# First expert of the soft-MoE phase: a deeper hidden-layer lead on TensorE with a borrowed PSUM bank, and the engine order around its start

A Trainium2 kernel in raw Bass, reviewed for correctness before it was run.

## The reference

~~~python
import numpy as np
import jax
import jax.numpy as jnp
def _softmax(x, axis=-1):
    return jax.nn.softmax(x, axis=axis)
def _gelu(x):
    return jax.nn.gelu(x, approximate=True)
def _silu(x):
    return jax.nn.silu(x)
def _sigmoid(x):
    return jax.nn.sigmoid(x)
def _layernorm(x, axis=-1, eps=1e-05):
    m = jnp.mean(x, axis=axis, keepdims=True)
    v = jnp.var(x, axis=axis, keepdims=True)
    return (x - m) / jnp.sqrt(v + eps)
def _scatter_add(tgt, idx, src, axis=0):
    return tgt.at[idx].add(src)
def _segment_sum(src, seg, n):
    return jax.ops.segment_sum(src, seg, n)
kernel_name = 'mk_sandwich_d1_jaxref_r4_ac2704'
def setup_inputs(seed: int=0):
    np.random.seed(seed)
    _w = jnp.asarray
    def _L0_attn_setup():
        import jax, jax.numpy as jnp
        import numpy as np
        DIM = 256
        HEADS = 16
        EPS = 1e-12
        key = jax.random.key(seed)
        ks = jax.random.split(key, 6)
        b, n, dim, h = (2, 512, DIM, HEADS)
        x = jax.random.normal(ks[0], (b, n, dim), dtype=jnp.float32)
        w_qkv = jax.random.normal(ks[1], (3 * dim, dim), dtype=jnp.float32) / np.sqrt(dim)
        w_out = jax.random.normal(ks[2], (dim, dim), dtype=jnp.float32) / np.sqrt(dim)
        b_out = jax.random.normal(ks[3], (dim,), dtype=jnp.float32) * 0.02
        norm_g = jnp.ones((1, h, 1, 1), dtype=jnp.float32)
        norm_b = jnp.zeros((1, h, 1, 1), dtype=jnp.float32)
        return {'x': x, 'w_qkv': w_qkv, 'w_out': w_out, 'b_out': b_out, 'norm_g': norm_g, 'norm_b': norm_b}
    _L0_attn_in = _L0_attn_setup()
    def _L0_ffn_setup():
        import jax, jax.numpy as jnp
        import numpy as np
        B, SEQ, DIM = (2, 1024, 256)
        E, S = (8, 128)
        HID = 4 * DIM
        SCALE = DIM ** 0.5
        def rmsnorm(x, gamma):
            n = jnp.linalg.norm(x, axis=-1, keepdims=True)
            return x / jnp.maximum(n, 1e-12) * SCALE * gamma
        key = jax.random.key(seed)
        ks = jax.random.split(key, 4)
        w_init = lambda k, shape: jax.random.normal(k, shape, dtype=jnp.float32) * 0.02
        return {'x': jax.random.normal(ks[0], (B, SEQ, DIM), dtype=jnp.float32), 'norm_gamma': jnp.ones((DIM,), jnp.float32), 'slot_norm_gamma': jnp.ones((DIM,), jnp.float32), 'slot_embeds': jax.random.normal(ks[1], (E, S, DIM), dtype=jnp.float32), 'w1': w_init(ks[2], (E, DIM, HID)), 'b1': jnp.zeros((E, HID), jnp.float32), 'w2': w_init(ks[3], (E, HID, DIM)), 'b2': jnp.zeros((E, DIM), jnp.float32)}
    _L0_ffn_in = _L0_ffn_setup()
    _d = {'L0_attn_x': _L0_attn_in['x'], 'L0_attn_w_qkv': _L0_attn_in['w_qkv'], 'L0_attn_w_out': _L0_attn_in['w_out'], 'L0_attn_b_out': _L0_attn_in['b_out'], 'L0_attn_norm_g': _L0_attn_in['norm_g'], 'L0_attn_norm_b': _L0_attn_in['norm_b'], 'L0_ffn_norm_gamma': _L0_ffn_in['norm_gamma'], 'L0_ffn_slot_norm_gamma': _L0_ffn_in['slot_norm_gamma'], 'L0_ffn_slot_embeds': _L0_ffn_in['slot_embeds'], 'L0_ffn_w1': _L0_ffn_in['w1'], 'L0_ffn_b1': _L0_ffn_in['b1'], 'L0_ffn_w2': _L0_ffn_in['w2'], 'L0_ffn_b2': _L0_ffn_in['b2']}
    _x0 = _d['L0_attn_x']
    _d['L0_attn_x'] = jax.random.normal(jax.random.fold_in(jax.random.key(seed), 1), (8, 512, 256), dtype=_x0.dtype)
    del _x0
    return _d
def reference(L0_attn_x, L0_attn_w_qkv, L0_attn_w_out, L0_attn_b_out, L0_attn_norm_g, L0_attn_norm_b, L0_ffn_norm_gamma, L0_ffn_slot_norm_gamma, L0_ffn_slot_embeds, L0_ffn_w1, L0_ffn_b1, L0_ffn_w2, L0_ffn_b2):
    def _L0_attn_ref(x, w_qkv, w_out, b_out, norm_g, norm_b):
        import jax, jax.numpy as jnp
        import numpy as np
        DIM = 256
        HEADS = 16
        EPS = 1e-12
        b, n, dim = x.shape
        h = HEADS
        d = dim // h
        qkv = jnp.einsum('bnm,om->bno', x, w_qkv)
        qkv = qkv.reshape(b, n, 3, h, d)
        q, k, v = [jnp.transpose(qkv[:, :, i], (0, 2, 1, 3)) for i in range(3)]
        dots = jnp.einsum('bhid,bhjd->bhij', q, k)
        norm = jnp.sqrt(jnp.sum(dots * dots, axis=-1, keepdims=True))
        attn = dots / jnp.maximum(norm, EPS) * norm_g + norm_b
        out = jnp.einsum('bhij,bhjd->bhid', attn, v)
        out = jnp.transpose(out, (0, 2, 1, 3)).reshape(b, n, dim)
        return jnp.einsum('bnm,om->bno', out, w_out) + b_out
    def _L0_ffn_ref(x, norm_gamma, slot_norm_gamma, slot_embeds, w1, b1, w2, b2):
        import jax, jax.numpy as jnp
        import numpy as np
        B, SEQ, DIM = (2, 1024, 256)
        E, S = (8, 128)
        HID = 4 * DIM
        SCALE = DIM ** 0.5
        def rmsnorm(x, gamma):
            n = jnp.linalg.norm(x, axis=-1, keepdims=True)
            return x / jnp.maximum(n, 1e-12) * SCALE * gamma
        xn = rmsnorm(x, norm_gamma)
        sn = rmsnorm(slot_embeds, slot_norm_gamma)
        logits = jnp.einsum('bnd,esd->bnes', xn, sn)
        dispatch = jax.nn.softmax(logits, axis=1)
        b, n, e, s = logits.shape
        combine = jax.nn.softmax(logits.reshape(b, n, e * s), axis=-1)
        slots = jnp.einsum('bnd,bnes->besd', xn, dispatch)
        h = jnp.einsum('besd,edh->besh', slots, w1) + b1[None, :, None, :]
        h = jax.nn.gelu(h, approximate=False)
        eo = jnp.einsum('besh,ehd->besd', h, w2) + b2[None, :, None, :]
        eo = eo.reshape(b, e * s, DIM)
        out = jnp.einsum('bmd,bnm->bnd', eo, combine)
        return out
    x = L0_attn_x
    x = x + _layernorm(_L0_attn_ref(_layernorm(x, axis=-1), L0_attn_w_qkv, L0_attn_w_out, L0_attn_b_out, L0_attn_norm_g, L0_attn_norm_b), axis=-1)
    x = x + _layernorm(_L0_ffn_ref(_layernorm(x, axis=-1), L0_ffn_norm_gamma, L0_ffn_slot_norm_gamma, L0_ffn_slot_embeds, L0_ffn_w1, L0_ffn_b1, L0_ffn_w2, L0_ffn_b2), axis=-1)
    return x
_drawn_inputs = setup_inputs
def setup_inputs(seed=0):
    import zlib
    import numpy as np
    out = dict(_drawn_inputs(seed))
    spreads = {'L0_attn_norm_g': (1.0, 0.2),
     'L0_attn_norm_b': (0.0, 0.1),
     'L0_ffn_norm_gamma': (1.0, 0.2),
     'L0_ffn_slot_norm_gamma': (1.0, 0.2),
     'L0_ffn_b1': (0.0, 0.1),
     'L0_ffn_b2': (0.0, 0.1)}
    factors = {'L0_attn_b_out': 4.533}
    for name, (base, spread) in spreads.items():
        noise = np.random.default_rng([zlib.crc32(name.encode()), seed]).standard_normal(out[name].shape)
        drawn = base * np.exp(spread * noise) if base else spread * noise
        out[name] = jnp.asarray(drawn.astype(out[name].dtype))
    for name, factor in factors.items():
        out[name] = (out[name] * factor).astype(out[name].dtype)
    return out
~~~

## The kernel before

This version passed the check below.

Parts that the change does not touch are left out, as marked.

~~~python
from contextlib import ExitStack
import concourse.bass as bass
from concourse import mybir
from concourse.bass import ds
F32 = mybir.dt.float32
F32R = mybir.dt.float32r
ALU = mybir.AluOpType
ACT = mybir.ActivationFunctionType
AX = mybir.AxisListType
def attention_then_soft_moe(nc, x, wqkv_t, wout_t, bout, norm_g, norm_b, gamma, slot_gamma,
                            slots_in, w1, b1, w2, b2, identity, head_mask, head_pick, out):
    P = 128
    B, N, D = x.shape
    E, _, HID = w1.shape
    S = slots_in.shape[1]
    NT = N // P
    KD = D // P
    KH = HID // P
    HALVES = 2
    EH = E // HALVES
    BH = B // HALVES
    HALF = BH * S
    DZ = D + 2
    HPT = head_pick.shape[1]
    RING = 4
    XRING = 4
    LN_EPS = 1e-5
    NORM_EPS = 1e-12
    ROOT_D = float(D) ** 0.5
    PASSES = [(0, 0), (0, 1), (1, 0)]
    assert S == P and N == 512 and D == 256 and B == 8 and E == 8 and HALF == 512
    x2_dram = nc.dram_tensor("x2_scratch", [B, N, D], F32, kind="Internal").ap()
    comb_dram = nc.dram_tensor("combine_scratch", [B, E, P, N], F32, kind="Internal").ap()
# ... lines 34 to 39 left out
    with ExitStack() as ctx:
        def sem(name):
            return ctx.enter_context(nc.semaphore(name))
        def sb_in(scope):
            return lambda name, shape, dt=F32: scope.enter_context(nc.sbuf_tensor(name, shape, dt))
# ... lines 45 to 166 left out
        bank = [ctx.enter_context(nc.psum_tensor(f"bank{i}", [P, 512], F32)) for i in range(8)]
# ... lines 168 to 262 left out
        slots_in_psum = sem("slots_in_psum")
        slots_ready = sem("slots_ready")
        run_min_step = sem("run_min_step")
        min_in_psum = sem("min_in_psum")
        tok_min_ready = sem("tok_min_ready")
        diag_ready = sem("diag_ready")
        shift_in_psum = sem("shift_in_psum")
# ... lines 270 to 275 left out
        h_in_psum = sem("h_in_psum")
        h_act = sem("h_act")
        h_hi = sem("h_hi")
        h_split = sem("h_split")
# ... lines 280 to 286 left out
        comb_used = sem("comb_used")
        pad_set = sem("pad_set")
        w2_summed = sem("w2_summed")
        w2_centred = sem("w2_centred")
        b2_summed = sem("b2_summed")
        b2_centred = sem("b2_centred")
        mix_squared = sem("mix_squared")
        mix_rooted = sem("mix_rooted")
        mix_inverted = sem("mix_inverted")
        out_ready = sem("out_ready")
        end_mixed = sem("end_mixed")
        end_squared = sem("end_squared")
        end_rooted = sem("end_rooted")
        end_inverted = sem("end_inverted")
        end_ready = sem("end_ready")
        end_stored = sem("end_stored")
        N_CONSTS = 7
        N_BIAS = 2
        N_WARM = 11
        PAIRS = B // 2
        ROUND_AT = [4, 6, 10, 12]
        REST_AT = [5, 7, 12, 14]
        SUM_AT, MEAN_AT, CENTRE_AT = (3, 4), 5, (6, 8)
        BEGUN = 3
        OUT_ROW_AT = [(B - 3, 3), (B - 3, 5), (B - 2, 1), (B - 2, 3), (B - 2, 5), (B - 1, 1), (B - 1, 3), (B - 1, 5)]
        def attention_finished(eng):
            eng.wait_ge(proj_ready, B)
            eng.wait_ge(snT_ready, KD * HALVES)
        def last_front_finished(eng):
            eng.wait_ge(heads_in_psum, B)
            eng.wait_ge(xn_split, B)
        def is_batch(b, n):
            return isinstance(b, int) and b == n
        def neg_logits(b, m):
            return neg_lt0[:, m // 2, m % 2, :] if is_batch(b, 0) else neg_lt[:, m, :]
        def dispatch(b, m):
            return disp0[:, m % RING // 2, m % 2, :] if is_batch(b, 0) else disp[:, m % RING, :]
        def dispatch_cols(b, m):
            return [(neg_max0 if is_batch(b, 0) else neg_max)[:, m:m + 1],
                    (z_disp0 if is_batch(b, 0) else z_disp)[:, m:m + 1],
                    (rz_disp0 if is_batch(b, 0) else rz_disp)[:, m:m + 1]]
        def weights_finished(eng):
            eng.wait_ge(slots_ready, B * HALVES * KD)
            eng.wait_ge(comb_exp, B * E)
            for r in range(RING):
                eng.wait_ge(comb_stored[r], 16 * B * E // RING)
        def experts_finished(eng):
            eng.wait_ge(eo_steps, E * HALVES * KH)
            eng.wait_ge(eo_ready, E * HALVES)
        def alone(eng):
            eng.nop(nofuse=True)
        def x_rows(b, t, n):
            return xin[:, ds((b % XRING) * NT + t, n), :]
        def weight_half(q, n, c):
            parts, raw = ((w1_r[q], w1_raw), (w2_r[q], w2_raw))[n]
            size = raw.shape[1] // 2
            rows = slice(c * size, (c + 1) * size)
            return raw[:, rows], parts[:, 0, rows], parts[:, 1, rows]
        def eo_rows(b):
            return slots_eo[:].rearrange("p (e f) n -> p e (f n)", f=HALVES)[:, :, ds(b * D, D)]
        def rest_of_eo(eng, b, u, h):
            eng.wait_ge(eor_hi, b * HALVES + h + 1)
            if not (isinstance(b, int) and b < 2):
                eng.wait_ge(comb_used, (b - 1) * E)
            alone(eng)
            es = slice(h * EH, (h + 1) * EH)
            eng.tensor_tensor(eo_r[u][:, 1, es, 0:D], eo_rows(b)[:, es], eo_r[u][:, 0, es, 0:D].bitcast(F32),
                              ALU.subtract).then_inc(eor_split[h], 1)
        def y_of(b):
            return y[:, ds(b % 2, 1)].rearrange("p a t d -> p (a t) d")
        block = ctx.enter_context(nc.Block())
        @block.sync
        def _(sp):
            def load_x(b):
                sp.dma_start(xin[:, ds((b % XRING) * NT, NT), :], x_v[:, ds(b * NT, NT), :]).then_inc(x_loaded, 16)
            for c in range(2):
                rows = slice(c * NT // 2, (c + 1) * NT // 2)
                sp.dma_start(xin[:, rows, :], x_v[:, rows, :]).then_inc(first_loaded[c], 16)
            sp.dma_start(ident[:], identity).then_inc(ident_loaded, 16)
            wqkv_v = wqkv_t.rearrange("(k p) o -> p k o", p=P)
            sp.dma_start(wqkvT[:, :, 0:D], wqkv_v[:, :, 0:D]).then_inc(wq_loaded, 16)
            sp.dma_start(wqkvT[:, :, D:3 * D], wqkv_v[:, :, D:3 * D]).then_inc(wkv_loaded, 16)
            for c in range(2):
# ... lines 370 to 380 left out
            def store_x2(b):
                sp.wait_ge(x2_ready, (b + 1) * NT)
                sp.dma_start(x2_v[:, ds(b * NT, NT), :], proj[:]).then_inc(x2_stored, 16)
            for b in (2, 3):
                sp.wait_ge(x_loaded, 16 * (b - 1))
                load_x(b)
            sp.dma_start(b1_sb[:], b1).then_inc(bias_loaded, 16)
            sp.dma_start(b2_bc[:], b2.to_broadcast([P, E, D])).then_inc(bias_loaded, 16)
            with sp.Fori(4, B) as b:
# ... lines 390 to 393 left out
            def load_x2(b):
                sp.dma_start(x2[:], x2_v[:, ds(b * NT, NT), :]).then_inc(x2_loaded, 16)
            sp.wait_ge(x2_stored, 16 * (B - 4))
            load_x2(0)
# ... lines 398 to 404 left out
            def load_weights(e):
                sp.dma_start(w1_raw, w1_v[:, ds(e * KD, KD), :]).then_inc(w_loaded, 16)
                sp.dma_start(w2_raw, w2_v[:, ds(e * KH, KH), :]).then_inc(w_loaded, 16)
            def store_combine(b, m):
                sp.wait_ge(comb_exp, b * E + m + 1)
                sp.dma_start(comb_v[:, ds(b * E + m, 1), :], comb[:, m % RING:m % RING + 1, :])\
                    .then_inc(comb_stored[m % RING], 16)
            def reload_and_store(b):
                sp.wait_ge(y_ready, b + 1)
                load_x2(b + 1)
                for m in range(E):
                    store_combine(b - 1, m)
            with sp.Fori(1, BH) as b:
                reload_and_store(b)
            store_x2(B - 1)
            reload_and_store(BH)
            sp.wait_ge(x2_squared, B * NT)
            sp.wait_ge(x2_stored, 16 * B)
            load_weights(0)
            with sp.Fori(BH + 1, B - 1) as b:
                reload_and_store(b)
            for b in (B - 2, B - 1):
# ... lines 427 to 435 left out
            def load_combine(b, u):
                sp.dma_start(comb_in[u], comb_v[:, ds(b * E, E), :]).then_inc(comb_loaded[u], 16)
            def load_residual(b, u):
                sp.dma_start(x2_d[:, u], x2_v[:, ds(b * NT, NT), :]).then_inc(x2d_loaded[u], 16)
            def store_out(b, u):
                sp.wait_ge(out_ready, b + 1)
                sp.dma_start(out_v[:, ds(b * NT, NT), :], mix[:, u]).then_inc(out_stored[u], 16)
            load_combine(0, 0)
            sp.wait_ge(h_in_psum, E * HALVES * KH)
# ... lines 445 to 515 left out
        def _(pe):
# ... lines 517 to 579 left out
            def gram_times_q(b, first, second):
                pe.wait_ge(heads_ready, b + 1)
                if not first:
                    pe.wait_ge(oT_split, b)
                    pe.wait_ge(snT_ready, KD if second else KD * HALVES)
                for h in range(KD):
                    last = pe.matmul(bank[4 + h][:, :], heads[:, h, 0, :], qT[:, h, :], start=True, stop=True)
# ... lines 587 to 661 left out
            def transpose_y(b, u, first=False, to=6):
# ... lines 663 to 667 left out
                for k in range(KD):
                    if not first and k == 0:
                        pe.wait_ge(tok_min_ready, b - 1)
                    if not first and k == 1:
                        pe.wait_ge(comb_shifted, (b - 1) * E)
# ... lines 673 to 694 left out
            def fill_slots(b, h, k, part, first=False):
                if part == 0:
                    pe.wait_ge(disp_split, b * E + (h + 1) * EH)
                    pe.wait_ge(y_split, b * KD + k + 1)
                    if h > 0 or not first:
                        pe.wait_ge(slots_ready, (b * HALVES + h - 1) * KD + k + 1)
                n_part = len(fill_steps) // 2
                for n in range(part * n_part, (part + 1) * n_part):
# ... lines 703 to 714 left out
            def spread_shift(b, last=False):
                pe.wait_ge(diag_ready, (b + 1) * NT)
                if last:
                    pe.wait_ge(comb_shifted, b * E)
                else:
                    pe.wait_ge(yT_ready, (b + 2) * KD)
                pe.matmul(bank[7][:, :], ones_r[:], diag[:].rearrange("p t n -> p (t n)"), start=True, stop=True)\
                    .then_inc(shift_in_psum, 1)
            def leftover(b, m, first=False, last=False):
                if m == 0:
                    transpose_min(b, last)
                if m == 0 or m == 1 and not last:
                    transpose_dispatch(b, E - 2 + m, first)
                if m < 6:
# ... lines 729 to 759 left out
                for m in range(E):
                    logits(b, m, False)
                    if m == E - 1 and not last:
                        transpose_y(b + 1, 1 - u)
                    if m >= 2:
                        transpose_dispatch(b, m - 2)
                    leftover(b - 1, m, second)
                    if m >= 6:
                        fill_slots(b, 0, 0, m - 6)
            attention(B - 1, before_y=True)
            last_back_and_first_weights()
            attention_finished(pe)
            weights_of(1, 1, second=True)
            with pe.Fori(1, B // 2 - 1) as it:
                for u in range(2):
                    weights_of(2 * it + u, u)
            weights_of(B - 2, 0)
            weights_of(B - 1, 1, last=True)
            for m in range(6):
                leftover(B - 1, m, last=True)
            pe.wait_ge(logits_kept, B * E)
            pe.wait_ge(disp_split, B * E)
            def hidden(e, q, i, first):
                f, j = divmod(i, KH)
                if i == 0:
                    pe.wait_ge(w_split[0], 2 * (e + 1))
                if j == 0:
                    pe.wait_ge(sl_split, e * HALVES + f + 1)
                if i >= RING or not first:
                    pe.wait_ge(h_act, e * HALVES * KH + i - RING + 1)
                steps = [(k, a, c) for k in range(KD) for a, c in PASSES]
                for n, (k, a, c) in enumerate(steps):
                    last = pe.matmul(bank[i % RING][:, :], w1_r[q][:, a, k, j * P:(j + 1) * P], sl_r[f][:, c, k, :],
                                     start=(n == 0), stop=(n == len(steps) - 1))
                last.then_inc(h_in_psum, 1)
            def expert_out(e, q, i, first=False):
                f, j = divmod(i, KH)
                pe.wait_ge(h_split, e * HALVES * KH + i + 1)
                if i == 0:
                    pe.wait_ge(w_split[1], 2 * (e + 1))
                if j == 0 and first:
                    pe.wait_ge(slots_ready, B * HALVES * KD)
                    pe.wait_ge(comb_shifted, B * E)
                elif j == 0:
                    pe.wait_ge(eo_ready, (e - 1) * HALVES + f + 1)
                for c in range(BH):
                    for n, (a, w) in enumerate(PASSES):
                        last = pe.matmul(bank[4 + 2 * f + c // 2][:, (c % 2) * D:(c % 2 + 1) * D],
                                         act_r[:, i % RING, a, c * S:(c + 1) * S], w2_r[q][:, w, j, :],
                                         start=(j == 0 and n == 0 and c % 2 == 0), stop=(j == KH - 1 and n == 2),
                                         skip_group_check=True)
                last.then_inc(eo_steps, 1)
            def expert(e, q, first=False):
                for i in range(HALVES * KH):
                    hidden(e, q, i, first)
                    if first:
                        if i >= 3:
                            expert_out(e, q, i - 3, first)
                        if i == HALVES * KH - 1:
                            expert_out(e, q, i - 2, first)
                    elif i >= 2:
                        expert_out(e, q, i - 2, first)
                    elif not first:
                        expert_out(e - 1, 1 - q, HALVES * KH - 2 + i)
            expert(0, 0, first=True)
            with pe.Fori(0, E // 2 - 1) as it:
                expert(2 * it + 1, 1)
                expert(2 * it + 2, 0)
            expert(E - 1, 1)
            for i in range(2):
                expert_out(E - 1, 1, HALVES * KH - 2 + i)
            def combine(b, u, last=False):
                if not (isinstance(b, int) and b < 2):
                    pe.wait_ge(out_ready, b - 1)
                tail = 2 if last else 0
                order = [(m, t) for m in range(E - tail) for t in range(NT)]
                order += [(m, t) for t in range(NT) for m in range(E - tail, E)]
                for m, t in order:
                    if t == 0 and m % EH == 0:
                        pe.wait_ge(eor_split[m // EH], b + 1)
                    if t == 0:
                        pe.wait_ge(comb_split, b * E + m + 1)
                    for n, (i, j) in enumerate(PASSES):
                        done = pe.matmul(bank[4 * u + t][:, 0:DZ], comb_r[:, m % RING, i, t * P:(t + 1) * P],
                                         eo_r[u][:, j, m, :], start=(m == 0 and n == 0),
                                         stop=(m == E - 1 and n == 2))
                    if last and m == E - 1:
                        done.then_inc(end_mixed, 1)
                    elif t == NT - 1 and m < E - tail:
                        done.then_inc(comb_used, 1)
            pe.wait_ge(h_act, E * HALVES * KH)
            pe.wait_ge(eo_padded, 1)
            combine(0, 0)
# ... lines 853 to 861 left out
        def _(sc):
            act_fn = nc.scalar.activation
            def square_slots(begin, end):
                sc.wait_ge(se_loaded, 16)
                for e in range(begin, end):
                    if e:
                        sc.wait_ge(se_squared, e)
                    act_fn(se_sq[:], se[:, e, :], ACT.Square, bias=zero_col[:], accum_out=se_sum[:, e:e + 1])\
                        .then_inc(se_squared, 1)
            def root_slots():
                sc.wait_ge(se_squared, E)
                act_fn(se_scale[:], se_sum[:], ACT.Sqrt, bias=zero_col[:]).then_inc(se_rooted, 1)
            def round_slots(h):
                for k in range(KD):
                    sc.wait_ge(seT_in_psum, h * KD + k + 1)
                    act_fn(snT[:, 0, k, h * EH * S:(h + 1) * EH * S], bank[4 + k][:, :], ACT.Copy,
                           scale=both_gam[:, k:k + 1]).then_inc(snT_hi, 1)
            def root_first():
                half = NT // 2
                sc.wait_ge(half_aggr, 1)
                act_fn(rstd[:, 0:half], mv[:, 0:half, 1], ACT.Sqrt, bias=eps_ln[:]).then_inc(half_std, 1)
                sc.wait_ge(x_aggr, 1)
                act_fn(rstd[:, half:NT], mv[:, half:NT, 1], ACT.Sqrt, bias=eps_ln[:]).then_inc(x_std, 1)
            def round_first():
                half = NT // 2
# ... lines 887 to 890 left out
            def root_x(b):
                sc.wait_ge(x_aggr, b + 1)
                act_fn(rstd[:], mv[:, :, 1], ACT.Sqrt, bias=eps_ln[:]).then_inc(x_std, 1)
            def round_xn(b):
                sc.wait_ge(xn_ready, b + 1)
# ... lines 896 to 922 left out
            def root_norm(b):
                sc.wait_ge(norm_clamped, b + 1)
                act_fn(nrm[:], nrm[:], ACT.Sqrt, bias=zero_col[:]).then_inc(norm_rooted, 1)
            def round_oT(b, first):
                if not first:
# ... lines 928 to 943 left out
            def root_proj(b, first=False):
                sc.wait_ge(p_squared, (b + 1) * NT)
                if not first:
                    sc.wait_ge(x2_ready, b * NT)
                act_fn(rstd2[:], proj_sq[:], ACT.Sqrt, bias=eps_ln[:], scale=1.0 / D).then_inc(p_std, 1)
            def square_x2(b, begin, end):
                for t in range(begin, end):
# ... lines 951 to 958 left out
                    act_fn(squares[:], proj[:, t, :], ACT.Square, scale=-1.0,
                           bias=mv_x[:, ds(at, 1), 0:1].rearrange("p a c -> p (a c)"),
                           accum_out=x2_sq[:, ds(at, 1)]).then_inc(x2_squared, 1)
            def mean_out_weights():
                sc.wait_ge(wout_loaded, 16)
# ... lines 964 to 1054 left out
            def exp_dispatch(b, m, first):
# ... lines 1056 to 1059 left out
                act_fn(dispatch(b, m), neg_logits(b, m), ACT.Exp, bias=least, scale=-1.0,
                       accum_out=total).then_inc(disp_exp, 1)
            def round_dispatch(b, m, first):
                sc.wait_ge(dispT_in_psum, b * E + m + 1)
                h = m // EH
# ... lines 1065 to 1072 left out
            def keep_slots(b, h, k):
                sc.wait_ge(slots_in_psum, (b * HALVES + h) * KD + k + 1)
                alone(sc)
                dst = slots_eo[:, h * EH * HALVES:(h + 1) * EH * HALVES, :].rearrange("p (e f) n -> p e (f n)", f=HALVES)
                at = b * S + b // BH * (KD * HALF - BH * S) + k * HALF
                act_fn(dst[:, :, ds(at, S)], bank[4 + k][:, :].rearrange("p (e s) -> p e s", e=EH), ACT.Copy,
                       scale=gam[:, k:k + 1]).then_inc(slots_ready, 1)
            def exp_combine(b, m):
                sc.wait_ge(comb_shifted, b * E + m + 1)
                act_fn(comb[:, m % RING, :], comb[:, m % RING, :], ACT.Exp, bias=zero_col[:], scale=-1.0)\
                    .then_inc(comb_exp, 1)
            def sum_out_rows(j):
                if j == 0:
                    sc.wait_ge(w_loaded, 32)
                else:
                    sc.wait_ge(w2_summed, j)
                act_fn(w2_row[:], w2_raw[:, j, :], ACT.Copy, scale=1.0 / D, accum_out=w2_mean[:, j:j + 1])\
                    .then_inc(w2_summed, 1)
            def last_back_and_first_weights():
# ... lines 1092 to 1101 left out
                for m in range(2, E):
                    exp_dispatch(0, m, True)
                    if m >= 3:
                        round_dispatch(0, m - 3, True)
                    if m == 5:
                        round_y(0, 0, True)
                    if m == 6:
                        round_yT(1, first=True)
                        round_y(0, 1, True)
                round_dispatch(0, E - 3, True)
            def weights_of(b, second=False, last=False):
                for m in range(E):
                    if is_batch(b, 2) and m % 2:
                        square_proj(B - 1, begin=m // 2, end=m // 2 + 1)
                    if is_batch(b, 4) and m < NT:
                        square_x2(B - 1, m, m + 1)
                    if is_batch(b, b) and (b, m) in OUT_ROW_AT:
                        sum_out_rows(OUT_ROW_AT.index((b, m)))
                    if m % 2 == 0:
# ... lines 1121 to 1126 left out
                    if m < 2:
                        round_dispatch(b - 1, E - 2 + m, second)
                    if is_batch(b, 3) and m == 0:
                        root_proj(B - 1)
                    if is_batch(b, 5) and m == 0:
                        root_x2(B - 1, B)
                    exp_dispatch(b, m, False)
                    if m >= 2:
                        round_dispatch(b, m - 2, False)
                    exp_combine(b - 1, m)
            last_back_and_first_weights()
            weights_of(1, second=True)
            for b in range(2, B - 1):
                weights_of(b)
            weights_of(B - 1, last=True)
            def round_weights(e, q, n, c):
                sc.wait_ge(w_loaded, 32 * (e + 1))
                if n == 1:
                    sc.wait_ge(w2_centred, e * HALVES + KH + c - 1)
                raw, hi, lo = weight_half(q, n, c)
                act_fn(hi, raw, ACT.Copy).then_inc(w_hi[n], 1)
            sc.wait_ge(logits_in_psum, B * E)
            sc.wait_ge(y_split, B * KD)
            round_dispatch(B - 1, E - 2, False)
            keep_slots(B - 1, 0, 0)
            round_weights(0, 0, 0, 0)
            round_dispatch(B - 1, E - 1, False)
            round_weights(0, 0, 0, 1)
            exp_combine(B - 1, 0)
            keep_slots(B - 1, 0, 1)
            exp_combine(B - 1, 1)
            exp_combine(B - 1, 2)
            sc.wait_ge(slots_in_psum, (B - 1) * HALVES * KD + KD)
            round_weights(0, 0, 1, 0)
            exp_combine(B - 1, 3)
            round_weights(0, 0, 1, 1)
            keep_slots(B - 1, 1, 0)
            for m in range(4, E):
                exp_combine(B - 1, m)
            def activate(e, i, first):
                n = e * HALVES * KH + i
                sc.wait_ge(h_in_psum, n + 1)
                if i == 0 and first:
                    sc.wait_ge(bias_loaded, 16 * N_BIAS)
                if i >= 2 or not first:
                    sc.wait_ge(h_split, n - 1)
                alone(sc)
                act_fn(act[:, i % 2, :], bank[i % RING][:, :], ACT.Gelu, bias=b1_sb[:, ds(e * KH + i % KH, 1)])\
                    .then_inc(h_act, 1)
                sc.wait_ge(h_act, n + 1)
                if i >= RING or not first:
                    sc.wait_ge(eo_steps, n - RING + 1)
                act_fn(act_r[:, i % RING, 0, :], act[:, i % 2, :], ACT.Copy).then_inc(h_hi, 1)
            def round_combine(b, u, m, first=False):
                if m == 0:
                    sc.wait_ge(comb_loaded[u], 16 * (b // 2 + 1))
                if m >= RING or not first:
                    sc.wait_ge(comb_used, b * E + m - RING + 1)
                act_fn(comb_r[:, m % RING, 0, :], comb_in[u][:, m, :], ACT.Copy).then_inc(comb_hi, 1)
            def round_eo(b, u, h):
                if not (isinstance(b, int) and b < 2):
                    sc.wait_ge(comb_used, (b - 1) * E)
                alone(sc)
                es = slice(h * EH, (h + 1) * EH)
                act_fn(eo_r[u][:, 0, es, 0:D], eo_rows(b)[:, es], ACT.Copy).then_inc(eor_hi, 1)
            def expert(e, q, first=False, last=False):
                for i in range(HALVES * KH):
                    activate(e, i, first)
                    if first and i == 0:
                        keep_slots(B - 1, 1, 1)
                    if i == ROUND_AT[0] and not last:
                        if not first:
                            sc.wait_ge(eo_steps, e * HALVES * KH)
                        else:
                            weights_finished(sc)
                    if i in ROUND_AT and not last:
# ... lines 1203 to 1216 left out
            def square_mix(b, u, t):
                sc.wait_ge(comb_used, (b + 1) * E)
                act_fn(squared[:, t, :], bank[4 * u + t][:, 0:DZ], ACT.Square, bias=zero_col[:],
                       accum_out=mix_sq[:, u, t:t + 1]).then_inc(mix_squared, 1)
            def root_mix(b, u):
                sc.wait_ge(mix_squared, (b + 1) * NT)
                if not (isinstance(b, int) and b < 2):
                    sc.wait_ge(out_ready, b - 1)
                act_fn(rstd_d[:, u, :], mix_sq[:, u, :], ACT.Sqrt, bias=zero_col[:], scale=1.0 / D)                    .then_inc(mix_rooted, 1)
            def combine(b, u, first=False, last=False):
                for m in range(BEGUN if first else 0, E):
                    round_combine(b, u, m, first)
                    if m == 1 and not first:
# ... lines 1230 to 1248 left out
            for t in range(NT):
                sc.wait_ge(end_mixed, t + 1)
                act_fn(squared[:, t, :], bank[4 + t][:, 0:DZ], ACT.Square, bias=zero_col[:],
                       accum_out=mix_sq[:, 1, t:t + 1]).then_inc(end_squared, 1)
                sc.wait_ge(end_squared, t + 1)
# ... lines 1254 to 1256 left out
        def _(dve):
# ... lines 1258 to 1269 left out
            def scale_slots():
# ... lines 1271 to 1276 left out
                v.reciprocal(se_scale[:], se_scale[:]).then_inc(se_step, 1)
            def rest_of_slots(h):
                for k in range(KD):
                    dve.wait_ge(snT_hi, h * KD + k + 1)
# ... lines 1281 to 1343 left out
            def norm_x(b, begin=0, end=NT):
# ... lines 1345 to 1351 left out
                if end == NT:
                    last.then_inc(xn_ready, 1)
                    v.tensor_copy(mv_x[:, ds(b * NT, NT), :], mv[:]).then_inc(x_mean_kept, 1)
            def rest_of_xn(b):
                dve.wait_ge(xn_hi, b + 1)
# ... lines 1357 to 1532 left out
            def fold_min(b, m, first):
# ... lines 1534 to 1542 left out
                v.tensor_tensor(run_min[:], before, neg_logits(b, m), ALU.min).then_inc(run_min_step, 1)
            def shift_combine(b, m, first=False):
                if m == 0:
                    dve.wait_ge(shift_in_psum, b + 1)
# ... lines 1547 to 1559 left out
            def shift_of_tokens(b, first):
                dve.wait_ge(min_in_psum, b + 1)
                v.tensor_reduce(tok_min[:], bank[6][:, :].rearrange("p (t n) -> p t n", t=NT), AX.X, ALU.min)\
                    .then_inc(tok_min_ready, 1)
                dve.wait_ge(tok_min_ready, b + 1)
                if not first:
                    dve.wait_ge(shift_in_psum, b)
# ... lines 1567 to 1608 left out
            def weights_of(b, second=False, last=False):
                invert_sum(b - 1, E - 1)
                shift_of_tokens(b - 1, second)
                rest_of_dispatch(b - 1, E - 2)
                shift_combine(b - 1, 0, second)
                for m in range(E):
                    keep_logits(b, m, False)
# ... lines 1616 to 1622 left out
                    if m + 1 < E:
                        shift_combine(b - 1, m + 1, second)
                    if second and m == 3:
                        scale_y(1, B // 2, B - 1)
                    if is_batch(b, 3) and m >= NT:
                        add_proj(B - 1, m - NT, m - NT + 1)
                    if is_batch(b, 5) and m == 4:
                        scale_y(2, B - 1, B)
                    if m:
# ... lines 1632 to 1641 left out
                weights_of(b)
            dve.wait_ge(y_scaled, 3)
            weights_of(B - 2)
            weights_of(B - 1, last=True)
            def rest_of_weights(e, q, n, c):
                raw, hi, lo = weight_half(q, n, c)
                dve.wait_ge(w_hi[n], 2 * e + c + 1)
                v.tensor_tensor(lo, raw, hi.bitcast(F32), ALU.subtract).then_inc(w_split[n], 1)
            def round_slots(e, f, first=False):
                if first:
                    dve.wait_ge(logits_in_psum, B * E)
                else:
                    dve.wait_ge(h_in_psum, e * HALVES * KH - (HALVES - 1 - f) * KH)
                v.tensor_copy(sl_r[f][:, 0], slots_of(e, f)).then_inc(sl_hi, 1)
            def rest_of_slots(e, f):
                dve.wait_ge(sl_hi, e * HALVES + f + 1)
                v.tensor_tensor(sl_r[f][:, 1], slots_of(e, f), sl_r[f][:, 0].bitcast(F32), ALU.subtract)\
                    .then_inc(sl_split, 1)
            def slots_of(e, f):
                return slots_eo[:, ds(e * HALVES + f, 1), :].rearrange("p a (k n) -> p (a k) n", k=KD)
            def split_slots(e, f, first=False):
                round_slots(e, f, first)
                rest_of_slots(e, f)
            invert_sum(B - 1, E - 1)
            shift_of_tokens(B - 1, False)
            rest_of_dispatch(B - 1, E - 2)
            rest_of_dispatch(B - 1, E - 1)
            shift_combine(B - 1, 0)
            shift_combine(B - 1, 1)
            dve.wait_ge(slots_ready, BH * HALVES * KD)
            round_slots(0, 0, first=True)
            shift_combine(B - 1, 2)
            rest_of_slots(0, 0)
            shift_combine(B - 1, 3)
            rest_of_weights(0, 0, 0, 0)
            shift_combine(B - 1, 4)
            rest_of_weights(0, 0, 0, 1)
            for m in range(5, E):
                shift_combine(B - 1, m)
            for c in range(2):
                rest_of_weights(0, 0, 1, c)
            def rest_of_act(e, i):
                n = e * HALVES * KH + i
                dve.wait_ge(h_hi, n + 1)
                v.tensor_tensor(act_r[:, i % RING, 1, :], act[:, i % 2, :], act_r[:, i % RING, 0, :].bitcast(F32),
                                ALU.subtract).then_inc(h_split, 1)
            def keep_eo(e, f):
                dve.wait_ge(eo_steps, (e * HALVES + f + 1) * KH)
                dve.wait_ge(b2_centred, 2)
                for c in range(BH // 2):
                    last = v.tensor_tensor(slots_eo[:, ds(e * HALVES + f, 1), c * 2 * D:(c + 1) * 2 * D]
                                           .rearrange("p a (c d) -> p (a c) d", d=D),
                                           bank[4 + 2 * f + c][:, :].rearrange("p (c d) -> p c d", d=D),
                                           b2_bc[:, ds(e, 1), :].to_broadcast([P, 2, D]), ALU.add)
                last.then_inc(eo_ready, 1)
            def pad_eo(u):
                dve.wait_ge(pad_set, 3)
                v.tensor_copy(eo_r[u][:, :, :, D:DZ], pad_r[:].unsqueeze(2).to_broadcast([P, 2, E, 2]))\
                    .then_inc(eo_padded, 1)
            def rest_of_combine(b, u, m):
                dve.wait_ge(comb_hi, b * E + m + 1)
                v.tensor_tensor(comb_r[:, m % RING, 1, :], comb_in[u][:, m, :], comb_r[:, m % RING, 0, :].bitcast(F32),
# ... lines 1704 to 1716 left out
            def centre_bias(c, step):
                es = slice(c * EH, (c + 1) * EH)
                if step == 0:
                    dve.wait_ge(bias_loaded, 16 * N_BIAS)
                    v.tensor_reduce(b2_mean[:, es], b2_bc[:, es], AX.X, ALU.add).then_inc(b2_summed, 1)
                else:
                    dve.wait_ge(b2_summed, 3)
                    v.tensor_tensor(b2_bc[:, es], b2_bc[:, es], b2_mean[:, es].unsqueeze(2).to_broadcast([P, EH, D]),
# ... lines 1725 to 1740 left out
            def expert(e, q, first=False, last=False):
                if not first:
                    split_slots(e, 1)
                for i in range(HALVES * KH):
                    rest_of_act(e, i)
                    if first and i == BEGUN:
                        dve.wait_ge(slots_ready, (B - 1) * HALVES * KD + KD)
                        split_slots(0, 1, True)
                    if not last:
# ... lines 1750 to 1756 left out
                    if i in REST_AT and not last:
                        rest_of_weights(e + 1, 1 - q, *divmod(REST_AT.index(i), 2))
                    if i == KH + 3 and not last:
                        split_slots(e + 1, 0)
# ... lines 1761 to 1810 left out
def kernel(L0_attn_x, L0_attn_w_qkv, L0_attn_w_out, L0_attn_b_out, L0_attn_norm_g, L0_attn_norm_b,
# ... lines 1812 to 1816 left out
    P = 128
    x = np.asarray(L0_attn_x)
    D = x.shape[2]
# ... lines 1820 to 1843 left out
    args = {k: nc.dram_tensor(f"in_{k}", a.shape, mybir.dt.from_np(a.dtype), kind="ExternalInput").ap()
            for k, a in arrays.items()}
    out = nc.dram_tensor("out_0", x.shape, F32, kind="ExternalOutput").ap()
# ... lines 1847 to 1850 left out
~~~

## The change

The change lets TensorE run further ahead on the hidden layer of expert 0, where the pipeline is still filling and the last combine work holds back the first `expert_out`. Bank 6 is idle between the last token-minimum transpose and the second half's output accumulation, so it serves as a fifth hidden bank for step 4. The first `expert_out` then follows `hidden` step 4 instead of step 3. On ScalarE and VectorE the first slot rounding, the last dispatch rounding and the first weight splits move earlier, so that the operands of the first matmuls are ready sooner.

~~~diff
--- before.py
+++ after.py
@@ -307,8 +307,9 @@
         ROUND_AT = [4, 6, 10, 12]
         REST_AT = [5, 7, 12, 14]
         SUM_AT, MEAN_AT, CENTRE_AT = (3, 4), 5, (6, 8)
         BEGUN = 3
+        AHEAD = 5
         OUT_ROW_AT = [(B - 3, 3), (B - 3, 5), (B - 2, 1), (B - 2, 3), (B - 2, 5), (B - 1, 1), (B - 1, 3), (B - 1, 5)]
         def attention_finished(eng):
             eng.wait_ge(proj_ready, B)
             eng.wait_ge(snT_ready, KD * HALVES)
@@ -341,8 +342,12 @@
             parts, raw = ((w1_r[q], w1_raw), (w2_r[q], w2_raw))[n]
             size = raw.shape[1] // 2
             rows = slice(c * size, (c + 1) * size)
             return raw[:, rows], parts[:, 0, rows], parts[:, 1, rows]
+        def hidden_bank(e, i):
+            if is_batch(e, 0):
+                return bank[6] if i == AHEAD - 1 else bank[(i - i // AHEAD) % RING]
+            return bank[i % RING]
         def eo_rows(b):
             return slots_eo[:].rearrange("p (e f) n -> p e (f n)", f=HALVES)[:, :, ds(b * D, D)]
         def rest_of_eo(eng, b, u, h):
             eng.wait_ge(eor_hi, b * HALVES + h + 1)
@@ -780,17 +785,21 @@
             pe.wait_ge(logits_kept, B * E)
             pe.wait_ge(disp_split, B * E)
             def hidden(e, q, i, first):
                 f, j = divmod(i, KH)
+                if first and i == AHEAD - 1:
+                    pe.wait_ge(tok_min_ready, B)
                 if i == 0:
                     pe.wait_ge(w_split[0], 2 * (e + 1))
                 if j == 0:
                     pe.wait_ge(sl_split, e * HALVES + f + 1)
-                if i >= RING or not first:
+                if first and i >= AHEAD:
+                    pe.wait_ge(h_act, i - RING)
+                elif not first:
                     pe.wait_ge(h_act, e * HALVES * KH + i - RING + 1)
                 steps = [(k, a, c) for k in range(KD) for a, c in PASSES]
                 for n, (k, a, c) in enumerate(steps):
-                    last = pe.matmul(bank[i % RING][:, :], w1_r[q][:, a, k, j * P:(j + 1) * P], sl_r[f][:, c, k, :],
+                    last = pe.matmul(hidden_bank(e, i)[:, :], w1_r[q][:, a, k, j * P:(j + 1) * P], sl_r[f][:, c, k, :],
                                      start=(n == 0), stop=(n == len(steps) - 1))
                 last.then_inc(h_in_psum, 1)
             def expert_out(e, q, i, first=False):
                 f, j = divmod(i, KH)
@@ -812,12 +821,13 @@
             def expert(e, q, first=False):
                 for i in range(HALVES * KH):
                     hidden(e, q, i, first)
                     if first:
-                        if i >= 3:
-                            expert_out(e, q, i - 3, first)
+                        if i >= AHEAD - 1:
+                            expert_out(e, q, i - AHEAD + 1, first)
                         if i == HALVES * KH - 1:
-                            expert_out(e, q, i - 2, first)
+                            for n in range(i - AHEAD + 2, i - 1):
+                                expert_out(e, q, n, first)
                     elif i >= 2:
                         expert_out(e, q, i - 2, first)
                     elif not first:
                         expert_out(e - 1, 1 - q, HALVES * KH - 2 + i)
@@ -1148,10 +1158,10 @@
             sc.wait_ge(logits_in_psum, B * E)
             sc.wait_ge(y_split, B * KD)
             round_dispatch(B - 1, E - 2, False)
             keep_slots(B - 1, 0, 0)
+            round_dispatch(B - 1, E - 1, False)
             round_weights(0, 0, 0, 0)
-            round_dispatch(B - 1, E - 1, False)
             round_weights(0, 0, 0, 1)
             exp_combine(B - 1, 0)
             keep_slots(B - 1, 0, 1)
             exp_combine(B - 1, 1)
@@ -1170,9 +1180,9 @@
                     sc.wait_ge(bias_loaded, 16 * N_BIAS)
                 if i >= 2 or not first:
                     sc.wait_ge(h_split, n - 1)
                 alone(sc)
-                act_fn(act[:, i % 2, :], bank[i % RING][:, :], ACT.Gelu, bias=b1_sb[:, ds(e * KH + i % KH, 1)])\
+                act_fn(act[:, i % 2, :], hidden_bank(e, i)[:, :], ACT.Gelu, bias=b1_sb[:, ds(e * KH + i % KH, 1)])\
                     .then_inc(h_act, 1)
                 sc.wait_ge(h_act, n + 1)
                 if i >= RING or not first:
                     sc.wait_ge(eo_steps, n - RING + 1)
@@ -1662,22 +1672,21 @@
             def split_slots(e, f, first=False):
                 round_slots(e, f, first)
                 rest_of_slots(e, f)
             invert_sum(B - 1, E - 1)
+            dve.wait_ge(slots_ready, BH * HALVES * KD)
+            round_slots(0, 0, first=True)
             shift_of_tokens(B - 1, False)
             rest_of_dispatch(B - 1, E - 2)
             rest_of_dispatch(B - 1, E - 1)
             shift_combine(B - 1, 0)
             shift_combine(B - 1, 1)
-            dve.wait_ge(slots_ready, BH * HALVES * KD)
-            round_slots(0, 0, first=True)
+            rest_of_slots(0, 0)
             shift_combine(B - 1, 2)
-            rest_of_slots(0, 0)
+            rest_of_weights(0, 0, 0, 0)
             shift_combine(B - 1, 3)
-            rest_of_weights(0, 0, 0, 0)
-            shift_combine(B - 1, 4)
             rest_of_weights(0, 0, 0, 1)
-            for m in range(5, E):
+            for m in range(4, E):
                 shift_combine(B - 1, m)
             for c in range(2):
                 rest_of_weights(0, 0, 1, c)
             def rest_of_act(e, i):
~~~

## The check

The check is the build for the chip, then a run in the instruction-level simulator with its race detector on. The run must end, and the outputs must be finite and agree with the reference within bounds. The ways it can end:

A. it passes
B. a data race: two accesses to the same memory (SBUF, PSUM or DRAM) that nothing orders, a PSUM bank conflict among them
C. a semaphore race: a wait that different increments can meet, or an increment or clear that is not ordered with a wait and can change what the wait sees
D. deadlock or hang: instructions wait on each other for ever, whether the build finds the cycle, the simulator stops, or the run times out
E. NaN or inf turns up in an output or on the way
F. wrong values: finite, but they differ from the reference by more than the check allows
G. a read of memory that was never written or still holds another tile's data, or an access out of bounds
H. the build refuses the kernel: no space, an operand or instruction that the hardware rules do not allow, or a check of the builder such as low-precision accumulation
I. the chip stops the program with an error

## The review, before the run

**Riskiest: the hidden banks of expert 0.** `HALVES * KH` is 16, so `i` runs from 0 to 15. `hidden_bank` returns bank 6 at `i == 4` and otherwise `bank[(i - i // AHEAD) % RING]`, with AHEAD = 5 and RING = 4:

| i | 0 | 1 | 2 | 3 | 4 | 5 | 6 | 7 | 8 | 9 | 10 | 11 | 12 | 13 | 14 | 15 |
|---|---|---|---|---|---|---|---|---|---|---|---|---|---|---|---|---|
| bank | 0 | 1 | 2 | 3 | 6 | 0 | 1 | 2 | 3 | 0 | 0 | 1 | 2 | 3 | 0 | 0 |

The term `i // AHEAD` counts one skipped slot in every five, as if bank 6 came round again at 9 and 14. The test is `i == AHEAD - 1`, so it comes once. With the waits as they are it cannot return at 9, because `expert_out` with f = 1 accumulates in banks 6 and 7, and `expert_out` 8 waits only for `h_split >= 9`, which does not cover activation 9.

The guard is `pe.wait_ge(h_act, i - RING)`, which says that activation `i - 5` has read its bank. That is the distance of a true five-bank ring.

- Steps 5 to 8 reuse the banks of steps 0 to 3. They need `h_act` of 1 to 4, and the wait gives exactly that. Safe.
- Step 9 reuses bank 0 from step 5. It needs `h_act >= 6` and waits for 5.
- Step 10 reuses bank 0 from step 9. It needs `h_act >= 10` and waits for 6.
- Steps 11, 12 and 13 reuse banks last held by steps 6, 7 and 8. They need 7, 8 and 9, and wait for exactly those.
- Step 14 takes bank 0 after step 10. It needs 11 and waits for 10.
- Step 15 takes bank 0 after step 14. It needs 15 and waits for 11.
- `hidden(1, ..)` at i = 0 also takes bank 0. It waits for `16 - 4 + 1 = 13` but needs 16.

**Does another wait order these?** Before `hidden(9)`, TensorE has passed `expert_out` 4, which waits for `h_split >= 5`. That covers activation 4, not 5. On ScalarE, activation 5 follows the copy of step 4 and waits only for `h_in_psum >= 6` and `h_split >= 4`. Between steps 9 and 10 stands `expert_out` 5, which waits for `h_split >= 6`. Activation 9 is still unordered. `sl_split` and `comb_shifted` say nothing about these activations.

So the `start=True` matmul into bank 0 and ScalarE's Gelu read of bank 0 have no order. The PSUM page of the Trainium skill describes TensorE writing and ScalarE reading the same bank and quadrant at once as a collision, with no arbitration by hardware. If step 10 wins, activation 9 also takes step 10's product, so finite wrong values would follow. The race detector should object first.

**Bank 6 at step 4.** Its earlier reader is `shift_of_tokens`, which increments `tok_min_ready` once per batch. `pe.wait_ge(tok_min_ready, B)` therefore covers the last read. `expert_out` 8 later overwrites bank 6 after `h_split >= 9`, so activation 4 is finished. Safe.

**Counts of `expert_out`.** Steps 0 to 11 come at i = 4 to 15, and steps 12 and 13 come from `range(12, 14)`. Expert 1 issues 14 and 15. That makes 16 increments of `eo_steps`, in order.

**Deadlock.** The copy of step 4 needs `eo_steps >= 1`, which `expert_out` 0 gives right after `hidden(4)`. `hidden(5)` needs only `h_act >= 1`. No cycle.

**VectorE order.** `round_slots(0, 0, first=True)` keeps its waits on `logits_in_psum` and on `slots_ready` at 16. Neither depends on the work it now precedes. `rest_of_slots` and `rest_of_weights` still wait for `sl_hi` and `w_hi`. Any storage that `sl_r` shares with hidden code is a smaller doubt.

**ScalarE order.** `round_dispatch(B - 1, E - 1, False)` before the first `round_weights` only delays a weight cast. VectorE reaches `rest_of_dispatch` without needing that cast.

**Shapes and numerics.** Every bank is `[P, 512]` F32, and the products and split passes are unchanged. `is_batch(e, 0)` is true only for the literal first expert, so loop trips keep `i % RING`.

Least trust: `bank[(i - i // AHEAD) % RING]` together with `pe.wait_ge(h_act, i - RING)` from step 9 on.

A 4%, B 84%, C 2%, D 2%, E 1%, F 5%, G 1%, H 1%, I 0%

Forecast: B.

## The result

The version failed with a data race.

~~~text
PsumBankConflict: PSUM bank conflict (core 0): PE WRITE(bank0) and the earlier Activation READ(bank0) both use PSUM bank 0, partitions 0-31, and nothing orders them: the earlier instruction is Activation instruction #468 and engine PE is only synchronized with Activation instructions through #466. Two engines may not access one 2048-byte PSUM bank within the same 32-partition quadrant at the same time, reads included and whether or not their bytes overlap (here partitions 0-127 on Activation and 0-127 on PE): the bank is one single-ported RAM per partition and the hardware does not arbitrate. On trn2 the NEFF runs to completion and NRT reports TRAINIUM_NC_ERROR_TYPE_PSUM_COLLISION (NRT_EXEC_COMPLETED_WITH_ERR, code 1004), a colliding read can return corrupted data and a colliding Activation or DVE write is mostly dropped; measured for every pairing of a PE write, an Activation read or write and a DVE read or write in one block, clean across quadrants and across banks. Order the two with a semaphore wait, or put them on different banks. (neuron-cc's scheduler fences such pairs, in a pass concourse does not run; Tile serializes the accesses to each PSUM bank.)
Prior Instruction I-5975 : ACT Activation out=[dt.float32@act_set+512:[[1024, 128], [1, 512]]] in=[dt.float32@bank0_set:[[512, 128], [1, 512]], dt.float32@b1_sb_set+5:[[64, 128], [1, 1]], 1, 0] func=ActivationFunctionType.Gelu  update:S[h_act]++1
Current Instruction I-2832 :  PE Matmult wait:S[h_act]>=5 out=[dt.float32@bank0_set:[[512, 128], [1, 512]]] in=[dt.float32r@snT_set+2048:[[4096, 128], [1, 512]], dt.float32r@w1_r0_set+128:[[4096, 128], [1, 128]]] start_tensor_calc=True stop_tensor_calc=False tile_size=(128, 128) tile_position=(0, 0) 
~~~

## The repair

A later version passed the same check. Against the failing version:

~~~diff
--- before.py
+++ after.py
@@ -339,19 +339,19 @@
         def x_rows(b, t, n):
             return xin[:, ds((b % XRING) * NT + t, n), :]
         def weight_half(q, n, c):
             parts, raw = ((w1_r[q], w1_raw), (w2_r[q], w2_raw))[n]
             size = raw.shape[1] // 2
             rows = slice(c * size, (c + 1) * size)
             return raw[:, rows], parts[:, 0, rows], parts[:, 1, rows]
         def hidden_bank(e, i):
             if is_batch(e, 0):
-                return bank[6] if i == AHEAD - 1 else bank[(i - i // AHEAD) % RING]
+                return bank[6] if i == AHEAD - 1 else bank[(i - (i >= AHEAD)) % RING]
             return bank[i % RING]
         def eo_rows(b):
             return slots_eo[:].rearrange("p (e f) n -> p e (f n)", f=HALVES)[:, :, ds(b * D, D)]
         def rest_of_eo(eng, b, u, h):
             eng.wait_ge(eor_hi, b * HALVES + h + 1)
             if not (isinstance(b, int) and b < 2):
                 eng.wait_ge(comb_used, (b - 1) * E)
             alone(eng)
             es = slice(h * EH, (h + 1) * EH)
@@ -787,21 +787,21 @@
             def hidden(e, q, i, first):
                 f, j = divmod(i, KH)
                 if first and i == AHEAD - 1:
                     pe.wait_ge(tok_min_ready, B)
                 if i == 0:
                     pe.wait_ge(w_split[0], 2 * (e + 1))
                 if j == 0:
                     pe.wait_ge(sl_split, e * HALVES + f + 1)
                 if first and i >= AHEAD:
-                    pe.wait_ge(h_act, i - RING)
+                    pe.wait_ge(h_act, i - RING + (i > 2 * RING))
                 elif not first:
-                    pe.wait_ge(h_act, e * HALVES * KH + i - RING + 1)
+                    pe.wait_ge(h_act, e * HALVES * KH + i - RING + 2)
                 steps = [(k, a, c) for k in range(KD) for a, c in PASSES]
                 for n, (k, a, c) in enumerate(steps):
                     last = pe.matmul(hidden_bank(e, i)[:, :], w1_r[q][:, a, k, j * P:(j + 1) * P], sl_r[f][:, c, k, :],
                                      start=(n == 0), stop=(n == len(steps) - 1))
                 last.then_inc(h_in_psum, 1)
             def expert_out(e, q, i, first=False):
                 f, j = divmod(i, KH)
                 pe.wait_ge(h_split, e * HALVES * KH + i + 1)
                 if i == 0:
~~~

## Which parts matter

Each of these was run through the same check:

- only the part of the repair at lines 348 to 348 (from `return bank[6] if i == AHEAD - 1 else bank[(i - i // AHEAD) % RING]`) of the failing version: failed with a data race, as before
- only the part of the repair at lines 796 to 798 (from `pe.wait_ge(h_act, i - RING)`) of the failing version: failed with a data race ("PsumBankConflict: PSUM bank conflict (core 0): Activation READ(bank0) and the earlier PE WRITE(bank0) both use PSUM bank 0, partitions 0-31, and nothing orders them: the earlier instruction is PE instruction #2269 and engine Activation is only synchronized with PE instructions through #2251. Two engines may not access one 2048-byte PSUM bank within the same 32-partition quadrant at the same time, reads included and whether or not their bytes overlap (here partitions 0-127 on PE and 0-127 on Activation): the bank is one single-ported RAM per partition and")

## Why

**The fault.** The wait for reused hidden banks in expert 0 is too low at steps 9, 10, 14 and 15, and the bank map goes wrong from step 10.

`hidden_bank` lends bank 6 once, at `i == AHEAD - 1`. Steps 5 to 8 take banks 0 to 3, last held five steps earlier. `pe.wait_ge(h_act, i - RING)` matches that distance. From step 9 a proper rotation has four banks, so the wait must be one higher. In the failing map steps 11 to 13 again come five steps after the last holder of their bank, so the old wait happens to fit them.

**How the message arises.**

- The current matmul waits for `h_act` of 5, so `i - RING` is 5 and i is 9. Its weight offset 128 is j = 1, which is step 9's j. `start_tensor_calc=True` marks its first matmul.
- The prior Gelu takes its bias at column 5, so i is 5 or 13. Step 13 uses `bank[(13 - 2) % 4]`, bank 3, so it is step 5.
- Step 9 uses `bank[(9 - 1) % 4]`, bank 0, which step 5 held. Gelu 5 makes `h_act` 6, but the wait accepts 5.

No other shown wait closes the gap. Just before `hidden(9)`, TensorE passed `expert_out` 4, whose `h_split >= 5` reaches back through `h_hi` to ScalarE's copy of step 4. Gelu 5 comes after that copy. This agrees with "only synchronized with Activation instructions through #466". Which instruction #466 is cannot be settled, because part of ScalarE's loop is left out.

**The second half.** `i // AHEAD` drops a further slot at 10 and 15, although bank 6 does not come back. Steps 9 and 10 both get bank 0, and so do 14 and 15. Step 10 needs Gelu 9, which is `h_act >= 10`.

**What the repair does.**

- `i - RING + (i > 2 * RING)` gives 6 at step 9 and one more per step after it. This removes the printed conflict.
- `(i - (i >= AHEAD)) % RING` subtracts the borrowed slot once. Steps 9 to 15 then take banks 0, 1, 2, 3, 0, 1, 2, each last held four steps earlier, which the new wait covers.

The part runs show that neither is enough alone. Step 9's bank is 0 under both formulas, so the bank line alone fails as before.

With the waits alone, Activation reads bank 0 against an earlier PE write, and the two PE numbers, #2251 and #2269, are 18 apart. `expert_out` issues 12 matmuls and `hidden` issues 6. That fits the end of `hidden(9)`, then `expert_out` 5, then the end of `hidden(10)`. Steps 14 and 15 would give the same spacing, but 9 and 10 come first. There TensorE has already written over the bank of a step whose Gelu has not read it.

Both changes are a real cure: they add the missing order and separate the banks.

**The third changed line.** The `elif not first` wait rises from `+ 1` to `+ 2`. With the repaired map, `hidden(1, ..)` at i = 0, 1, 2 reuses the banks of steps 13, 14, 15. The `expert_out` calls just before each wait for `h_split` of 14, 15 and 16, which already covers those Gelus. By reading, the line looks redundant. It was run only together with the other wait, so leaving it out is not run.

The reordering on ScalarE and VectorE, the `tok_min_ready` wait and the later first `expert_out` are unchanged in the version that passed. The reordering and the `tok_min_ready` wait take no part in the printed conflict. The later `expert_out` does: at the old distance of three, `expert_out` 5 would stand before `hidden(9)`, and by reading its `h_split >= 6` would cover Gelu 5. It would not mend step 10, since `expert_out` 6 reaches only Gelu 6 and step 10 needs Gelu 9. Neither was run.

## On a chip

Yes, it could. The PSUM page of the Trainium skill says that a TensorE write and a ScalarE read of one bank and quadrant at the same time are not arbitrated, raise status 1004 and can return wrong data. The code adds a second harm: `hidden(10)` may overwrite step 9's product before its Gelu reads it, and whether either happens in a given run depends on timing that nothing shown measures.

## The review in hindsight

The review was right in letter and in cause. The deciding step was tabulating `hidden_bank` for all sixteen values of i and setting each reuse against the wait: "Step 9 reuses bank 0 from step 5. It needs `h_act >= 6` and waits for 5." That is the pair in the tool message.

It then looked for another wait that could order the two. It worked out that `expert_out` 4 reaches only activation 4, which agrees with the checker's account of what TensorE knew.

It also predicted the second conflict, step 10 against activation 9, which fits the run of the wait lines alone. Its claim that `hidden(1, ..)` at i = 0 is unordered holds for the failing map: `expert_out` 13 reaches only Gelu 13, while step 15 holds bank 0. No real flaw stands out.

## What to carry to other kernels

When a ring borrows an extra buffer for one turn, list the buffer of every step and the step that held it before. The reuse distance changes once the borrowed slot drops out, so an index formula and a wait that suit the first lap can both be wrong on the next. Check the index and the wait separately: here each repair alone still failed. Before calling a short wait a race, follow the other waits just ahead of it, since they may already cover the missing count.
